# A change to a kernel

A Trainium2 kernel in raw Bass. Each change is traced through the code before it is run; then its result is given, and at the end why.

## The inputs

From the reference program:

~~~python
kernel_name = 'mk_audio_tower_d2_tok_audfeat1024_r4_a8d014'
~~~

The reference program's inputs, by name, type and shape:

~~~text
x: float32 [64, 32, 125]
L0_tok_W: float32 [256, 512]
L0_attn_W_qkv: float32 [256, 4096]
L0_attn_W_out: float32 [2048, 256]
L0_ffn_router_w: float32 [256, 8]
L0_ffn_w1: float32 [8, 256, 704]
L0_ffn_v1: float32 [8, 256, 704]
L0_ffn_w2: float32 [8, 704, 256]
L0_ffn_bias: float32 [256]
L1_attn_w_attn: float32 [256, 768]
L1_attn_b_attn: float32 [768]
L1_attn_la_attn: float32 [256, 16]
L1_attn_lb_attn: float32 [16, 768]
L1_attn_w_proj: float32 [256, 256]
L1_attn_b_proj: float32 [256]
L1_attn_la_proj: float32 [256, 16]
L1_attn_lb_proj: float32 [16, 256]
L1_attn_kv_scale: float32 []
L1_attn_kv_zero_point: float32 []
L1_ffn_W1: float32 [1024, 256]
L1_ffn_b1: float32 [1024]
L1_ffn_W2: float32 [256, 1024]
L1_ffn_b2: float32 [256]
~~~

## The kernel

This version passes the check below. Parts that the changes do not touch are left out, as marked.

~~~python
from contextlib import ExitStack
import concourse.bass as bass
from concourse import mybir
F32 = mybir.dt.float32
BF16 = mybir.dt.bfloat16
I32 = mybir.dt.int32
U32 = mybir.dt.uint32
ALU = mybir.AluOpType
ACT = mybir.ActivationFunctionType
AX = mybir.AxisListType
RMAX = bass.bass_isa.ReduceOp.max
P = 128
B, S, D = 64, 15, 256
T = B * S
NC = 2
TC = T // NC
GRP = 4 * S
# ... lines 18 to 20 left out
NT = T // 120
DK = D // P
# ... lines 23 to 25 left out
NE, F = 8, 704
# ... lines 27 to 29 left out
MAGIC = 1.5 * 2.0 ** 23
TOPK = 2
NH1, HD1 = 16, 16
NU = NT // 2
LORA, LORA_SCALE = 16, 2.0
H1 = 1024
HM = H1 // P
HALF = P // 2
NHALF = (TOPK * T) // HALF + NE
NSLOT = NHALF // 2
FH = F // 2
TT = 120
# ... lines 42 to 44 left out
def build(nc, a, out):
    ctx = ExitStack()
    with ctx:
        def sb(name, shape, dt=F32):
            return ctx.enter_context(nc.sbuf_tensor(name, shape, dt))
        def sem(name):
            return ctx.enter_context(nc.semaphore(name))
        ps = ctx.enter_context(nc.psum_tensor("ps", [P, 8, 512], F32))
# ... lines 53 to 56 left out
        ident = sb("ident", [P, P])
# ... lines 58 to 63 left out
        arena = sb("arena", [P, 12352])
        def cut(n0, n):
            return arena[:, n0:n0 + n]
# ... lines 67 to 84 left out
        ys = nc.dram_tensor("ys", (TOPK * T + NSLOT * P, D), F32, kind="Internal").ap()
# ... lines 86 to 90 left out
        y_sb = cut(6016, 512).rearrange("p (b d) -> p b d", b=2)
        y_got = cut(6528, 4096).rearrange("p (n t d) -> p n t d", n=TOPK, t=NT)
        up_b = cut(6528, DK * 2 * F).rearrange("p (k n) -> p k n", k=DK)
        down_b = hn_flat[:, 0:6 * D]
        def small(n0, n, rows=TT):
# ... lines 96 to 116 left out
        row_work = cut(5760, 2 * NSLOT).rearrange("p (n s) -> p n s", n=2)
        left = small(1206, 64).rearrange("p (t e) -> p t e", t=NT)
        row_hot = cut(3072, TOPK * NT * P // 2).bitcast(BF16).rearrange("p (i r) -> p i r", i=TOPK * NT)
        tile_hot = cut(4608, TOPK * NT * 5 * NSLOT // 2).bitcast(BF16).rearrange("p (i w s) -> p i w s", i=TOPK * NT, w=5)
# ... lines 121 to 127 stand in the diff
        expert_of = sb("expert_of", [1, NHALF], I32)
        router = sb("router", [P, DK, NE])
        ROUTE_COLS = TT + NE + NE * NE + NHALF + TOPK * NT + P
        route_const = cut(7808, ROUTE_COLS)[0:TT]
        dump_row = cut(7808 + ROUTE_COLS, NSLOT)
        before = route_const[:, 0:TT]
# ... lines 134 to 137 left out
        choice_no = half_no[:, 0:TOPK * NT]
        token_no = route_const[:, TT + NE + 64 + NHALF:TT + NE + 64 + NHALF + 1]
        row_no = route_const[:, TT + NE + 64 + NHALF + 16:ROUTE_COLS]
        ones = sb("ones", [TT, TT], BF16)
# ... lines 142 to 152 stand in the diff
        q1 = lay(0, 4096).rearrange("p (f s m) -> p f s m", f=DK, s=B)
        q1_sets = lay(0, 4096).rearrange("p (f s r q) -> p f s r q", f=DK, s=B, r=2)
        k1 = lay(4096, 7680).rearrange("p (j f t) -> p j f t", j=4, f=DK)
# ... lines 156 to 161 stand in the diff
        blocks1_parts = [lay(25856, 2048), cut(7680, 2048)]
        blocks1 = [part.rearrange("p (i m) -> p i m", i=16) for part in blocks1_parts]
        blocks1_rows = [part.rearrange("p (n k) -> p n k", k=GP) for part in blocks1_parts]
        oT1 = cut(512, 1920).rearrange("p (f t) -> p f t", f=DK)
        w_up = lay(28160, 2048)
        w_down = lay(30208, 2048)
        w_up_q = lay(32256, 1024).bitcast(BF16).rearrange("p (k n) -> p k n", k=DK)
        w_down_q = lay(33280, 1024).bitcast(BF16).rearrange("p (k n) -> p k n", k=HM)
# ... lines 170 to 177 stand in the diff
        hid_q = lay(12864, 3840).bitcast(BF16).rearrange("p (m t) -> p m t", m=HM)
        x_m = lay(18048, 1920).rearrange("p (k t) -> p k t", k=DK)
        out_sb = lay(20000, 1920).rearrange("p (k t) -> p k t", k=DK)
        tok_in, x_late_in = [sem(f"tok_in{k}") for k in range(KT_TOK // 2)], sem("x_late_in")
        pe_in, ident_in, mask0_in = sem("pe_in"), sem("ident_in"), sem("mask0_in")
        wqkv_in, wout_in, expert_in = sem("wqkv_in"), sem("wout_in"), sem("expert_in")
# ... lines 184 to 197 left out
        route_in, route_const_in, rows_stored = sem("route_in"), sem("route_const_in"), sem("rows_stored")
        logits_done, rows_turned, rows_copied = sem("logits_done"), sem("rows_turned"), sem("rows_copied")
# ... lines 200 to 205 left out
        x_loaded, y_stored = ([sem(f"{name}{b}") for b in range(2)] for name in ("x_loaded", "y_stored"))
        x_turned, x_copied = sem("x_turned"), sem("x_copied")
        up_done, gelu_done, hid_set = sem("up_done"), sem("gelu_done"), sem("hid_set")
        hid_turned, hidT_a, hidT_b = sem("hid_turned"), sem("hidT_a"), sem("hidT_b")
        down_done, y_copied = sem("down_done"), sem("y_copied")
        up_staged, down_staged = sem("up_staged"), sem("down_staged")
        got = [sem(f"got{c}") for c in range(NC)]
# ... lines 213 to 218 stand in the diff
            sem("proj1_done"), sem("qk1_copied"), sem("k1_step"), sem("k1_set"))
        v1_done, v1_biased, v1_step, v1_copied = sem("v1_done"), sem("v1_biased"), sem("v1_step"), sem("v1_copied")
        inv_set = sem("inv_set")
# ... lines 222 to 235 left out
        y_mixed, y_turned, h_moe = sem("y_mixed"), sem("y_turned"), sem("h_moe")
# ... lines 237 to 242 left out
        def bank(b, n=TC):
            return ps[:, b, 0:n]
# ... lines 245 to 257 left out
        def keep_warm(pe, n, b=7):
            for _ in range(n):
                pe.matmul(bank(b, P), mean_w[:, :], mean_w[:, :], start=True, stop=True)
# ... lines 261 to 309 left out
        def _(sp):
# ... lines 311 to 316 left out
            sp.dma_start(ident[:, :], a["identity"]).then_inc(ident_in, 16)
            sp.dma_start(mask0, a["mask0"]).then_inc(mask0_in, 16)
            sp.dma_start(w_out, a["w_out"][0]).then_inc(wout_in, 16)
# ... lines 320 to 325 stand in the diff
            def next_weights(i):
                sp.wait_ge(qk_done, 6 * i)
                sp.dma_start(w_qkv, a["w_qkv"][i]).then_inc(wqkv_in, 16)
            next_weights(1)
            sp.dma_start(experts[:, 1, :], a["experts"][1]).then_inc(expert_in, 16)
            with sp.Fori(2, NPAIR) as i:
# ... lines 332 to 335 left out
                sp.dma_start(experts[:, i, :], a["experts"][i]).then_inc(expert_in, 16)
            next_out_weights(NPAIR - 1)
# ... lines 338 to 357 stand in the diff
                    sp.dma_start(y_got[0:TT, n, 4 * c:4 * c + 4, :],
                                 ys[r0:r0 + TC, :].rearrange("(t p) d -> p t d", p=TT)).then_inc(got[c], 16)
            sp.wait_ge(down_done, NSLOT)
# ... lines 361 to 363 left out
            for c in range(NC):
                for m in range(DK):
                    sp.wait_ge(final[c], m + 1)
                    sp.dma_start(out[:, m, c * TC:(c + 1) * TC], out_sb[:, m, c * TC:(c + 1) * TC]).then_inc(out_done, 16)
            sp.wait_ge(out_done, 16 * NC * DK)
        @block.tensor
        def _(pe):
# ... lines 371 to 524 left out
            pe.matmul(pos, ones[:, :], chosen[:, NT, :].unsqueeze(1).broadcast_to([TT, NT + 1, NE]),
                      start=True, stop=False, skip_group_check=True)
            for t in range(NT):
                pe.matmul(pos[:, t + 1:NT + 1, :], ones[:, :],
                          chosen[:, t, :].unsqueeze(1).broadcast_to([TT, NT - t, NE]),
# ... lines 530 to 536 stand in the diff
                        pe.wait_ge(hot_set, i // NT + 1)
                    mm = pe.matmul(out, row_hot[0:TT, i, :],
                                   tile_hot[0:TT, i, columns, :].rearrange("p w s -> p (w s)"),
# ... lines 540 to 546 stand in the diff
            def turn_rows(u, b):
                pe.wait_ge(x_loaded[b], 16 * u + 16)
                for k in range(DK):
                    mm = pe.transpose(ps[:, 7, k * P:(k + 1) * P], x_in_sb[:, b, k * P:(k + 1) * P], ident[:, :])
                mm.then_inc(x_turned, 1)
            def up(t, b, e, banks, both=True):
                if both:
                    pe.wait_ge(up_staged, 2 * t + banks[0] // 2 + 1)
                for j in banks:
# ... lines 556 to 562 left out
                    mm.then_inc(up_done, 1)
# ... lines 564 to 576 left out
            def down(t, b, first=False, both=True):
# ... lines 578 to 592 left out
                mm.then_inc(down_done, 1)
# ... lines 594 to 605 left out
                if at > 0:
                    down(t - 1, 1 - b, at == 1)
# ... lines 608 to 613 stand in the diff
                expert_tile(u, 0)
                expert_tile(u, 1)
# ... lines 616 to 638 stand in the diff
            ln_pe_var(pe, 2, 0)
            keep_warm(pe, 4, 0)
# ... lines 641 to 652 left out
            def values1(c):
# ... lines 654 to 656 left out
                for t in range(4 * c, 4 * c + 4):
                    for k in range(DK):
                        mm = pe.matmul(ps[:, value_bank(t // 2), (t % 2) * D:(t % 2 + 1) * D],
                                       hn[:, k, 2 * t:2 * t + 2, :], w_att[:, k, 2 * D:3 * D],
                                       start=(k == 0), stop=(k == DK - 1))
                    if t % 2:
                        mm.then_inc(v1_done, 1)
# ... lines 664 to 670 stand in the diff
                pe.wait_ge(k1_half, c + 1)
                pe.wait_ge(k1_set, c + 1)
                pe.matmul(bank(u).rearrange("p (n k) -> p n k", k=S), ident_b[:, :],
                          mask1_b.unsqueeze(1).broadcast_to([P, 2 * NH1, S]), start=True, stop=False,
                          skip_group_check=True)
                for g in range(4):
                    for f in range(DK):
                        for i in range(4):
                            seq = (4 * u + g) * 4 + i
                            at = (g * DK + f) * GRP
                            mm = pe.matmul(ps[32 * i:32 * i + 32, u, at:at + GRP].rearrange("p (j k) -> p j k", j=4),
                                           q1[:, f, seq, :], k1[:, :, f, seq * S:(seq + 1) * S], start=False, stop=True,
                                           skip_group_check=True)
# ... lines 684 to 789 left out
        def _(act):
# ... lines 791 to 797 left out
            def copy_qk(i, c, first, banks):
                for n in range(3):
# ... lines 800 to 804 left out
                    else:
                        act.activation(qT[:, c * GC:(c + 1) * GC, n - 1, 0:GRP],
                                       bank(banks[n]).rearrange("p (g q) -> p g q", g=GC), ACT.Copy,
                                       scale=HD0 ** -0.5).then_inc(qk_copied, 1)
# ... lines 809 to 819 left out
            def copy_values(i, first):
# ... lines 821 to 823 left out
                for half in range(2):
                    for r in range(2):
                        ins = act.activation(
# ... lines 827 to 855 left out
            def copy_rows(c):
                for n in range(2 * c, 2 * c + 2):
                    act.wait_ge(rows_turned, n + 1)
                    act.activation(hn_rows[0:TT, 2 * n:2 * n + 2, :], ps[0:TT, n, :], ACT.Copy).then_inc(rows_copied, 1)
            ln_act_square(act, 1, 0)
            ln_act_sqrt(act, 1, 0)
            ln_act_square(act, 1, 1)
# ... lines 863 to 868 stand in the diff
            copy_rows(1)
            def copy_x(t, b):
                act.wait_ge(x_turned, t + 1)
                act.activation(x_T[:, b, :, :], bank(7, D), ACT.Copy).then_inc(x_copied, 1)
            def stage_down(t, at=2):
                e = act.value_load(expert_of[0:1, bass.ds(2 * t + 1, 1)], min_val=0, max_val=NE - 1)
                if at > 1:
                    act.wait_ge(down_done, t)
                act.activation(down_b, experts[:, e, W2_AT:W2_AT + 6 * D], ACT.Copy).then_inc(down_staged, 1)
            def expert_tile(t, b, at=2):
                for j in range(2):
                    act.wait_ge(up_done, 4 * t + j + 1)
                    act.activation(hid[:, b, j * FH:(j + 1) * FH], bank(j, FH), ACT.Gelu).then_inc(gelu_done, 1)
# ... lines 882 to 884 left out
                if at != 3:
                    copy_x(t + 1, 1 - b)
# ... lines 887 to 892 stand in the diff
            expert_tile(0, 0, at=0)
            expert_tile(1, 1, at=1)
            with act.Fori(1, NSLOT // 2) as u:
                expert_tile(2 * u, 0)
                expert_tile(2 * u + 1, 1)
# ... lines 898 to 903 stand in the diff
                ln_act_sqrt(act, 2, c)
            def copy_k1(c):
                for i in range(2):
                    act.wait_ge(proj1_done, 4 * c + i + 1)
                    act.activation(kq[:, c, i, :], bank(i if c == 0 else 5 + 2 * i), ACT.Relu,
                                   bias=b_k[:, i:i + 1], scale=inv_scale).then_inc(qk1_copied, 1)
            def copy_q1(c):
                if c == 0:
                    act.wait_ge(lay_zeroed, 1)
                for i in range(2):
# ... lines 914 to 922 stand in the diff
                act.activation(k1[:, 3, :, c * TC:(c + 1) * TC], kq[:, c, :, :], ACT.Copy,
# ... lines 924 to 930 stand in the diff
                            v1B[64 * r:64 * r + 64, GC * c + half:GC * (c + 1):2, :, HD1 * r:HD1 * (r + 1)],
                            v1[64 * half:64 * half + 64, 4 * c:4 * c + 4, :]
                            .rearrange("p t (n r d) -> p t n r d", r=2, d=HD1)[:, :, :, r, :], ACT.Identity,
                            bias=minus_zero[64 * half:64 * half + 64])
# ... lines 935 to 938 left out
            def copy_probs1(u):
                for n in range(4) if u < NU - 1 else (0, 2):
# ... lines 941 to 943 left out
                    act.activation(pT1_banks[:, u % 2, n, :], ps[:, turn_bank(u, n), :], ACT.Copy).then_inc(pt1_copied, 1)
            def copy_out1(u):
                act.wait_ge(pv1_done, u + 1)
                act.activation(oT1[:, :, u * 4 * GRP:(u + 1) * 4 * GRP],
# ... lines 948 to 954 stand in the diff
            copy_k1(1)
# ... lines 956 to 981 left out
            for c in range(NC):
                act.activation(x_m[:, :, c * TC:(c + 1) * TC], hn_dense[:, :, c * TC:(c + 1) * TC], ACT.Copy,
                               bias=MAGIC, scale=q_stat[:, 28:29]).then_inc(x_rounded, 1)
            for m in range(HM):
                act.wait_ge(up1_done, m + 1)
                act.activation(hid1[:, m, :].rearrange("p (c t) -> p c t", c=NC),
                               ps[:, 2 * (m % 4):2 * (m % 4) + 2, 0:TC], ACT.Gelu, bias=b_up[:, m:m + 1],
                               scale=q_stat[:, 20:21]).then_inc(hid1_set, 1)
            act.wait_ge(hid_inv, 1)
            for n in range(HM):
                c, m = n // 4, n % 4 * 2
                part = hid1[:, m:m + 2, c * TC:(c + 1) * TC]
# ... lines 994 to 1000 left out
        def _(dve):
# ... lines 1002 to 1017 left out
            def rows(c):
# ... lines 1019 to 1104 left out
            for n in range(TOPK):
                rest = left if n else prob
# ... lines 1107 to 1138 left out
            for n in range(TOPK):
                dve.tensor_tensor(row_hot[0:TT, n * NT:(n + 1) * NT, :], over(slot_row[:, n * NT:(n + 1) * NT], 2, [TT, NT, P]),
                                  over(row_no, 1, [TT, NT, P]), ALU.is_equal).then_inc(hot_set, 1)
# ... lines 1142 to 1155 left out
            for w in range(3):
                i = dve.tensor_tensor(tile_hot[0:TT, :, 2 + w, :], tile_is[0:TT], over(gate_parts[:, w, :], 2, hot), ALU.mult)
            i.then_inc(gate_hot_set, 1)
            step(dve.tensor_scalar(empty, number, 0.0, None, ALU.is_equal))
# ... lines 1160 to 1166 stand in the diff
                                             ALU.add, ALU.add).then_inc(h_moe, 1)
            def gate_values(t, b):
                for j in range(2):
                    dve.wait_ge(gelu_done, 2 * t + j + 1)
                    dve.wait_ge(up_done, 4 * t + j + 3)
                    part = hid[:, b, j * FH:(j + 1) * FH]
                    dve.tensor_tensor(part, bank(2 + j, FH), part, ALU.mult).then_inc(hid_set, 1)
            def copy_turned(t, b):
                dve.wait_ge(hid_turned, 2 * t + 2)
                dve.tensor_copy(hid_T[:, b, 4, :], ps[:, 5, 0:P])
                dve.tensor_copy(hid_T[0:F - 5 * P, b, 5, :], ps[0:F - 5 * P, 5, P:2 * P]).then_inc(hidT_b, 1)
            def copy_y(u, b, first=False):
                dve.wait_ge(down_done, 2 * u + b + 1)
                if not first:
                    dve.wait_ge(y_stored[b], 16 * u)
                dve.tensor_scalar(y_sb[:, b, :], bank(6, D), slot_gate[:, bass.ds(2 * u + b, 1)], None, ALU.mult)\
                    .then_inc(y_copied, 1)
            def stage_up(t, part, e, first=False):
                if not first:
                    dve.wait_ge(up_done, 4 * t - 2 + 2 * part)
                dve.tensor_copy(up_b[:, :, part * F:(part + 1) * F],
                                experts[:, e, 0:DK * 2 * F].rearrange("p (k n) -> p k n", k=DK)
                                [:, :, part * F:(part + 1) * F]).then_inc(up_staged, 1)
            def second_expert(t):
                return dve.value_load(expert_of[0:1, bass.ds(2 * t + 1, 1)], min_val=0, max_val=NE - 1)
            def expert_tile(u, b, at=2):
# ... lines 1193 to 1198 left out
                gate_values(t, b)
                if at != 3:
# ... lines 1201 to 1206 stand in the diff
            e = second_expert(0)
            for part in range(2):
                stage_up(0, part, e, first=True)
            dve.wait_ge(gates_turned, 1)
            dve.memset(hid_T[HALF:P, :, 5, :], 0.0)
            dve.tensor_copy(slot_gate[:, :], ps[:, 5, 0:NSLOT]).then_inc(gates_set, 1)
            for n in range(1, 3):
                dve.wait_ge(gates_set, n)
                dve.tensor_tensor(slot_gate[:, :], slot_gate[:, :], ps[:, 5, n * NSLOT:(n + 1) * NSLOT],
# ... lines 1216 to 1254 stand in the diff
                ln_dve_invert(dve, 2, c)
                ln_dve_scale(dve, 2, c)
            def keys1(c):
                part = kq[:, c, :, :]
                dve.wait_ge(qk1_copied, 4 * c + 2)
                dve.tensor_scalar(part, part, 255.0, MAGIC, ALU.min, ALU.add).then_inc(k1_step, 1)
                dve.wait_ge(k1_step, 2 * c + 1)
                dve.tensor_scalar(part, part, MAGIC, kv_zero, ALU.subtract, ALU.subtract).then_inc(k1_step, 1)
                dve.wait_ge(k1_step, 2 * c + 2)
                for j in range(3):
                    ins = dve.tensor_scalar(k1[:, j, :, c * TC:(c + 1) * TC], part, quarter[:, j:j + 1], None, ALU.mult)
                ins.then_inc(k1_half, 1)
            def bias_values1(c):
                for n in range(2 * c, 2 * c + 2):
                    dve.wait_ge(v1_done, n + 1)
                    dve.scalar_tensor_tensor(v1[:, 2 * n:2 * n + 2, :],
                                             ps[:, value_bank(n), :].rearrange("p (t n) -> p t n", t=2), inv_scale,
                                             b_v_levels.unsqueeze(1).broadcast_to([P, 2, D]),
                                             ALU.mult, ALU.add).then_inc(v1_biased, 1)
            def values1(c):
                part = v1[:, 4 * c:4 * c + 4, :]
# ... lines 1276 to 1278 left out
                dve.tensor_scalar(part, part, MAGIC + 255.0, MAGIC, ALU.min, ALU.subtract).then_inc(v1_step, 1)
            def stats1(u, n):
                return stat1[:, u, n, :].unsqueeze(2).broadcast_to([P, 2 * NH1, S])
            def less_max1(u):
                rows = sc1[:, u, :, :]
# ... lines 1284 to 1287 left out
                dve.tensor_tensor(rows, scored, stats1(u, 0), ALU.subtract).then_inc(s1_less, 1)
            def sums1(u):
                dve.wait_ge(exp1_done, u + 1)
                dve.tensor_reduce(stat1[:, u, 1, :], sc1[:, u, :, :], AX.X, ALU.add).then_inc(sum1_done, 1)
                dve.wait_ge(sum1_done, u + 1)
                dve.reciprocal(stat1[:, u, 2, :], stat1[:, u, 1, :]).then_inc(rec1_done, 1)
            def place_probs1(u):
                dve.wait_ge(t1_done, 4 * u - 4)
                dve.wait_ge(rec1_done, u + 1)
                for i in range(place_split(u)):
                    rows = slice(32 * i, 32 * i + 32)
# ... lines 1299 to 1305 stand in the diff
            dve.wait_ge(b_v_set, 1)
            less_max1(0)
# ... lines 1308 to 1328 left out
            def add_out1(c):
                for m in range(DK):
                    dve.wait_ge(out1_done, 2 * c + m + 1)
                    part = h[:, m, c * TC:(c + 1) * TC]
# ... lines 1333 to 1386 left out
            for c in range(NC):
                part = x_q[:, :, c * TC:(c + 1) * TC]
# ... lines 1389 to 1403 left out
            def clip_low(n):
                c, m = n // 4, n % 4 * 2
                dve.wait_ge(hid_rounded, n + 1)
                dve.tensor_scalar(hid_q[:, m:m + 2, c * TC:(c + 1) * TC], hid1[:, m:m + 2, c * TC:(c + 1) * TC],
                                  MAGIC, q_stat[:, 54:55], ALU.subtract, ALU.max).then_inc(hid_clipped, 1)
            def clip_high(n):
                c, m = n // 4, n % 4 * 2
                part = hid_q[:, m:m + 2, c * TC:(c + 1) * TC]
                dve.wait_ge(hid_clipped, n + 1)
                dve.tensor_scalar(part, part, q_stat[:, 55:56], None, ALU.min).then_inc(hid_q_set, 1)
# ... lines 1414 to 1419 left out
            for m in range(DK):
                dve.wait_ge(down1_done, DK + m + 1)
                dve.scalar_tensor_tensor(out_sb[:, m, TC:T], bank(2 + m), q_stat[:, 21:22], h[:, m, TC:T],
                                         ALU.mult, ALU.add).then_inc(final[1], 1)
# ... lines 1424 to 1429 stand in the diff
            pool.memset(qT[:, :, :, GRP:GP], 0.0).then_inc(q_zeroed, 1)
            pool.wait_ge(hn_set, 2)
            pool.memset(sc[:, :, :, :, GRP:GP], 0.0).then_inc(blocks_zeroed, 1)
            def normalise(i, c):
                n = 2 * i + c
                pool.wait_ge(rec_done, n + 1)
                part = sc[:, c, :, :, 0:GRP].rearrange("p g r k -> p (g r) k")
                pool.tensor_tensor(part, part, stat0[:, c, 2, :].unsqueeze(2).broadcast_to([P, 2 * GC, GRP]),
                                   ALU.mult).then_inc(prob_set, 1)
# ... lines 1439 to 1441 left out
            def load_rows(t):
                pool.indirect_dma_start(
                    out=x_in_sb[:, t % 2, :], out_offset=None, in_=hs,
                    in_offset=bass.IndirectOffsetOnAxis(ap=row_in[:, t:t + 1], axis=0)).then_inc(x_loaded[t % 2], 16)
            def store_rows(t):
                pool.wait_ge(y_copied, t + 1)
                pool.indirect_dma_start(
                    out=ys, out_offset=bass.IndirectOffsetOnAxis(ap=row_out[:, t:t + 1], axis=0),
                    in_=y_sb[:, t % 2, :], in_offset=None).then_inc(y_stored[t % 2], 16)
            pool.wait_ge(route_const_in, 32)
            pool.tensor_copy(before_b, before).then_inc(before_set, 1)
            pool.wait_ge(rows_stored, 16 * NC)
            pool.wait_ge(rows_in_set, 1)
# ... lines 1455 to 1479 stand in the diff
                    ins = pool.tensor_tensor(blocks1_rows[u % 2][rows, :, S * i:S * i + S], sc1[rows, u, :, :],
                                             stat1[rows, u, 2, :].unsqueeze(2).broadcast_to([32, 2 * NH1, S]), ALU.mult)
                ins.then_inc(prob1_low, 1)
# ... lines 1483 to 1488 left out
            for c in range(NC):
                pool.wait_ge(ln_xc_set, 2 * 3 + c + 1)
                for m in range(DK):
                    part = h[:, m, c * TC:(c + 1) * TC]
                    pool.tensor_scalar(part, part, b_down[:, m:m + 1], None, ALU.add).then_inc(h_biased, 1)
# ... lines 1494 to 1497 left out
            for m in range(DK):
                pool.wait_ge(out_scaled, m + 1)
                part = out_sb[:, m, 0:TC]
# ... lines 1501 to 1521 left out
def layer1_masks():
    import numpy as np
# ... lines 1524 to 1530 stand in the diff
    from concourse.bass_utils import run_bass_kernel_spmd as run
    v = {k: np.asarray(x) for k, x in inputs.items()}
# ... lines 1533 to 1536 left out
    arrays = {
# ... lines 1538 to 1557 left out
    row = np.concatenate([NE - r8, (r8[None, :] <= r8[:, None]).ravel(),
                          np.arange(NHALF)]).astype(np.float32)
    arrays["route_const"] = np.concatenate([
        (r120[:, None] < r120[None, :]).astype(np.float32), np.tile(row, (TT, 1)),
# ... lines 1562 to 1567 stand in the diff
                                     v["L1_attn_lb_proj"]], axis=1)
    arrays["small1"] = np.concatenate([
        v["L1_attn_b_attn"][0:2 * D].reshape(4, P).T, v["L1_attn_b_proj"].reshape(DK, P).T,
# ... lines 1571 to 1587 left out
    got = r.results[0]["out_dram"]
    return got.transpose(2, 1, 0).reshape(B, S, D)
~~~

## The check

Each version is built for the chip and then run in the instruction-level simulator with its race detector on. The run must end, and the outputs must be finite and agree with the reference within bounds. A version can fail by a data race, a semaphore race, a deadlock, NaN or inf, wrong values, a read of memory that it has not written, or a refusal by the build. The simulator fills memory that was never written with NaN and refuses most reads of bytes that still belong to an earlier tile.

## Change 1, to the kernel above

~~~diff
--- before.py
+++ after.py
@@ -121,7 +121,12 @@
         tile_is = cut(5376, TOPK * NT * NSLOT // 2).bitcast(BF16).rearrange("p (i s) -> p i s", i=TOPK * NT)
         gate_parts = cut(5632, 24).bitcast(BF16).rearrange("p (w i) -> p w i", w=3)[0:TT]
         gate_left = cut(5664, 16)[0:TT]
-        before_b = cut(10880, TT // 2).bitcast(BF16)[0:TT]
+        before_b = cut(10400, TT // 2).bitcast(BF16)[0:TT]
+        last_hot = sb("last_hot", [P, 2, T], BF16)
+        zeros = sb("zeros", [P, D])
+        token_row = cut(9344, T)
+        y_parts = [cut(2048, 384).bitcast(BF16).rearrange("p (w d) -> p w d", w=3),
+                   cut(3400, 384).bitcast(BF16).rearrange("p (w d) -> p w d", w=3)]
         row_in = sb("row_in", [P, NSLOT], U32)
         row_out = sb("row_out", [P, NSLOT], U32)
         slot_gate = sb("slot_gate", [P, NSLOT])
@@ -142,11 +147,14 @@
         moe_bias = sb("moe_bias", [P, DK])
         w_att = cut(10624, 1536).rearrange("p (k n) -> p k n", k=DK)
         w_proj = cut(0, 512).rearrange("p (k n) -> p k n", k=DK)
-        lora_att_a, lora_att_b = arena[0:LORA, 512:768], arena[0:LORA, 768:1536]
-        lora_proj_a, lora_proj_b = arena[0:LORA, 1536:1792], arena[0:LORA, 1792:2048]
-        small1 = cut(12160, 37)
+        w_proj_raw = cut(9856, 512).rearrange("p (k n) -> p k n", k=DK)
+        lora = cut(8256, 1536)[0:LORA]
+        lora_att_a, lora_att_b = lora[:, 0:256], lora[:, 256:1024]
+        lora_proj_a, lora_proj_b = lora[:, 1024:1280], lora[:, 1280:1536]
+        small1 = cut(12160, 39)
         b_qk, b_proj, b_up, b_down = small1[:, 0:4], small1[:, 4:6], small1[:, 6:14], small1[:, 14:16]
         kv_scale, kv_zero, quarter, mask1 = small1[:, 16:17], small1[:, 17:18], small1[:, 18:22], small1[:, 22:37]
+        half = small1[:, 37:39]
         wide = experts[:, :, :].rearrange("p e n -> p (e n)")
         def lay(n0, n):
             return wide[:, n0:n0 + n]
@@ -156,6 +164,7 @@
         kq = lay(11776, 1920).rearrange("p (c f t) -> p c f t", c=NC, f=DK)
         v1 = lay(13696, 2048).rearrange("p (t n) -> p t n", t=NT)
         v1B = lay(15744, 4096).rearrange("p (g n d) -> p g n d", g=NG, n=NH1 // 2)
+        v1B_flat = lay(15744, 4096)
         sc1 = lay(19840, 1920).rearrange("p (u n k) -> p u n k", u=NU, k=S)
         pT1 = lay(21760, 4096).rearrange("p (b i s r q) -> p b i s r q", b=2, i=16, s=4, r=2)
         pT1_banks = lay(21760, 4096).rearrange("p (b n m) -> p b n m", b=2, n=4)
@@ -170,8 +179,8 @@
         stat1 = cut(2432, 384).rearrange("p (u s n) -> p u s n", u=NU, s=3)
         q_stat = lay(34496, 64)
         b_v, b_v_levels = cut(2816, 256), cut(3072, 256)
-        inv_scale, q_scale, minus_zero = cut(3328, 1), cut(3329, 1), cut(3330, 1)
-        b_q, b_k = cut(3331, 2), cut(3333, 2)
+        inv_scale, minus_zero, q_scale = cut(3328, 1), cut(3330, 1), cut(3344, 2)
+        b_q, b_k = cut(3346, 4).rearrange("p (f r) -> p f r", f=DK), cut(3333, 2)
         mask1_b = cut(3336, 8).bitcast(BF16)[:, 0:S]
         hid1 = lay(4096, 7680).rearrange("p (m t) -> p m t", m=HM)
         x_q = lay(11904, 960).bitcast(BF16).rearrange("p (k t) -> p k t", k=DK)
@@ -213,6 +222,10 @@
         att1_in, small1_in, bv_in, ffn1_in = sem("att1_in"), sem("small1_in"), sem("bv_in"), sem("ffn1_in")
         lora_done, lora_added, lay_zeroed = sem("lora_done"), sem("lora_added"), sem("lay_zeroed")
         late_zeroed = sem("late_zeroed")
+        zeros_set, ys_zeroed, token_in, last_hot_set = (
+            sem("zeros_set"), sem("ys_zeroed"), sem("token_in"), sem("last_hot_set"))
+        y_left = sem("y_left")
+        y_split, lora_scaled, v_zeroed = sem("y_split"), sem("lora_scaled"), sem("v_zeroed")
         b_v_set, mask1_set, ident_b_set, pt1_copied_late = (
             sem("b_v_set"), sem("mask1_set"), sem("ident_b_set"), sem("pt1_copied_late"))
         proj1_done, qk1_copied, k1_step, k1_set = (
@@ -320,6 +333,9 @@
             sp.dma_start(router[:, :, :], a["router"]).then_inc(route_in, 16)
             sp.dma_start(moe_bias[:, :], a["moe_bias"]).then_inc(route_in, 16)
             sp.dma_start(experts[:, 0, :], a["experts"][0]).then_inc(expert_in, 16)
+            sp.wait_ge(zeros_set, 1)
+            sp.dma_start(ys[0:TOPK * T, :].rearrange("(t p) d -> p t d", p=TT),
+                         zeros[0:TT, :].unsqueeze(1).broadcast_to([TT, TOPK * NT, D])).then_inc(ys_zeroed, 16)
             def next_out_weights(i):
                 sp.wait_ge(wo_done, 4 * i)
                 sp.dma_start(w_out, a["w_out"][i]).then_inc(wout_in, 16)
@@ -338,20 +354,20 @@
             sp.wait_ge(wo_done, 4 * NPAIR)
             sp.dma_start(route_const, a["route_const"]).then_inc(route_const_in, 16)
             sp.dma_start(dump_row, a["dump_row"]).then_inc(route_const_in, 16)
+            sp.dma_start(lora, a["lora"]).then_inc(att1_in, 16)
+            sp.dma_start(w_att, a["w_att"]).then_inc(att1_in, 16)
+            sp.dma_start(cut(9856, 512), a["w_proj"]).then_inc(att1_in, 16)
             for c in range(NC):
                 sp.wait_ge(rows_copied, 2 * (c + 1))
                 sp.dma_start(hs[c * TC:(c + 1) * TC, :].rearrange("(t p) d -> p t d", p=TT),
                              hn_rows[0:TT, 4 * c:4 * c + 4, :]).then_inc(rows_stored, 16)
-            sp.wait_ge(expert_in, 16 * NE)
+            sp.wait_ge(lora_added, 6)
+            sp.dma_start(token_row, a["token_row"]).then_inc(token_in, 16)
+            sp.dma_start(small1, a["small1"]).then_inc(small1_in, 16)
+            sp.wait_ge(last_hot_set, 2)
+            sp.wait_ge(up_done, 4 * (NSLOT - 1))
             for b in range(2):
-                sp.wait_ge(x_loaded[b], 16)
-            sp.wait_ge(rows_stored, 16 * NC)
-            sp.dma_start(w_att, a["w_att"]).then_inc(att1_in, 16)
-            sp.dma_start(cut(0, 512), a["w_proj"]).then_inc(att1_in, 16)
-            sp.dma_start(arena[0:LORA, 512:2048], a["lora"]).then_inc(att1_in, 16)
-            sp.dma_start(small1, a["small1"]).then_inc(small1_in, 16)
-            for b in range(2):
-                sp.wait_ge(y_stored[b], 16 * ((NSLOT + 1 - b) // 2))
+                sp.wait_ge(y_stored[b], 16 * ((NSLOT - 1 - b) // 2))
             for c in range(NC):
                 for n in range(TOPK):
                     r0 = n * T + c * TC
@@ -530,7 +546,22 @@
                           start=False, stop=False, skip_group_check=True)
             mm = pe.matmul(pos, before_b, chosen, start=False, stop=True, skip_group_check=True)
             mm.then_inc(count_done, 1)
-            keep_warm(pe, 14)
+            pe.wait_ge(att1_in, 48)
+            pe.wait_ge(lora_scaled, 2)
+            pe.wait_ge(rows_copied, 4)
+            def fold_att(k, n):
+                pe.matmul(ps[:, 2 * k + n, 0:384], ident[:, :], w_att[:, k, n * 384:(n + 1) * 384],
+                          start=True, stop=False)
+                pe.matmul(ps[:, 2 * k + n, 0:384], lora_att_a[:, k * P:(k + 1) * P],
+                          lora_att_b[:, n * 384:(n + 1) * 384], start=False, stop=True).then_inc(lora_done, 1)
+            def fold_proj(k):
+                pe.matmul(ps[:, 4, k * D:(k + 1) * D], ident[:, :], w_proj_raw[:, k, :], start=True, stop=False)
+                pe.matmul(ps[:, 4, k * D:(k + 1) * D], lora_proj_a[:, k * P:(k + 1) * P], lora_proj_b,
+                          start=False, stop=True).then_inc(lora_done, 1)
+            fold_att(0, 0)
+            fold_att(0, 1)
+            fold_att(1, 0)
+            keep_warm(pe, 2)
             def to_slots(columns, out):
                 for i in range(TOPK * NT):
                     if i % NT == 0:
@@ -540,7 +571,9 @@
                                    start=(i == 0), stop=(i == TOPK * NT - 1))
                 return mm
             to_slots(slice(0, 2), ps[:, 6, 0:2 * NSLOT]).then_inc(turned_to_slots, 1)
-            keep_warm(pe, 8)
+            fold_att(1, 1)
+            fold_proj(0)
+            fold_proj(1)
             pe.wait_ge(gate_hot_set, 1)
             to_slots(slice(2, 5), ps[:, 5, 0:3 * NSLOT]).then_inc(gates_turned, 1)
             keep_warm(pe, 10)
@@ -608,6 +641,7 @@
             pe.wait_ge(experts_set, 1)
             pe.wait_ge(expert_in, 16 * NE)
             turn_rows(0, 0)
+            pe.wait_ge(lora_added, 6)
             expert_tile(0, 0, at=0)
             expert_tile(0, 1, at=1)
             with pe.Fori(1, NSLOT // 2) as u:
@@ -616,23 +650,23 @@
             expert_tile(NSLOT // 2, 0, at=3)
             turn_hidden(NSLOT - 1, 0)
             down(NSLOT - 1, 0, both=False)
-            pe.wait_ge(att1_in, 48)
-            for k in range(DK):
-                for n in range(2):
-                    pe.matmul(ps[:, 2 * k + n, 0:384], lora_att_a[:, k * P:(k + 1) * P],
-                              lora_att_b[:, n * 384:(n + 1) * 384], start=True, stop=True)
-                mm = pe.matmul(bank(4 + k, D), lora_proj_a[:, k * P:(k + 1) * P], lora_proj_b, start=True, stop=True)
-            mm.then_inc(lora_done, 1)
-            keep_warm(pe, 16)
-            pe.wait_ge(lora_added, 1)
-            for t in range(NT):
-                if t == 4:
-                    keep_warm(pe, 8)
-                pe.wait_ge(y_mixed, t + 1)
+            def add_rows(c):
+                pe.wait_ge(y_mixed, 4 * c + 4)
+                pe.wait_ge(hid_set, 2 * NSLOT)
                 for m in range(DK):
-                    mm = pe.transpose(ps[:, 2 * (t // 4) + m, (t % 4) * TT:(t % 4 + 1) * TT],
-                                      y_got[0:TT, 0, t, m * P:(m + 1) * P], ident[0:TT, 0:TT])
+                    for t in range(4 * c, 4 * c + 4):
+                        pe.matmul(ps[:, 2 * c + m, (t % 4) * TT:(t % 4 + 1) * TT], y_got[0:TT, 0, t, m * P:(m + 1) * P],
+                                  ident[0:TT, 0:TT], start=True, stop=False, skip_group_check=True)
+                for n, rows in enumerate((P, HALF)):
+                    for w in range(3):
+                        pe.wait_ge(y_split, 3 * n + w + 1)
+                        for m in range(DK):
+                            mm = pe.matmul(bank(2 * c + m), y_parts[n][0:rows, w, m * P:(m + 1) * P],
+                                           last_hot[0:rows, n, c * TC:(c + 1) * TC], start=False,
+                                           stop=(n == 1 and w == 2), skip_group_check=True)
                 mm.then_inc(y_turned, 1)
+            for c in range(NC):
+                add_rows(c)
             for c in range(NC):
                 ln_pe(pe, 2, c, h_after_moe)
             keep_warm(pe, 4, 0)
@@ -664,7 +698,7 @@
             def scores1(u):
                 c = u // 2
                 if u == 0:
-                    pe.wait_ge(lay_zeroed, 3)
+                    pe.wait_ge(lay_zeroed, 5)
                     pe.wait_ge(mask1_set, 1)
                     pe.wait_ge(ident_b_set, 1)
                 pe.wait_ge(qk1_copied, 4 * c + 4)
@@ -863,6 +897,9 @@
             ln_act_sqrt(act, 1, 1)
             load_table(act, ACT.Exp)
             copy_rows(0)
+            act.wait_ge(att1_in, 48)
+            act.activation(lora_att_a, lora_att_a, ACT.Copy, scale=LORA_SCALE).then_inc(lora_scaled, 1)
+            act.activation(lora_proj_a, lora_proj_a, ACT.Copy, scale=LORA_SCALE).then_inc(lora_scaled, 1)
             act.wait_ge(route_step, LOGITS_LESS)
             act.activation(prob, prob, ACT.Exp).then_inc(route_exp, 1)
             load_table(act, ACT.Gelu)
@@ -887,6 +924,14 @@
             def copy_hidden(t, b):
                 act.wait_ge(hid_turned, 2 * t + 1)
                 act.activation(hid_T[:, b, 0:4, :], ps[:, 4, :], ACT.Copy).then_inc(hidT_a, 1)
+            for i in range(4):
+                k, n = i // 2, i % 2
+                act.wait_ge(lora_done, i + 1)
+                act.activation(w_att[:, k, n * 384:(n + 1) * 384], ps[:, i, 0:384], ACT.Copy).then_inc(lora_added, 1)
+            act.wait_ge(rows_stored, 16 * NC)
+            for k in range(DK):
+                act.wait_ge(lora_done, 5 + k)
+                act.activation(w_proj[:, k, :], ps[:, 4, k * D:(k + 1) * D], ACT.Copy).then_inc(lora_added, 1)
             act.wait_ge(experts_set, 1)
             act.wait_ge(expert_in, 16 * NE)
             copy_x(0, 0)
@@ -898,6 +943,10 @@
             expert_tile(NSLOT - 1, 0, at=3)
             copy_hidden(NSLOT - 1, 0)
             load_table(act, ACT.Sqrt)
+            act.wait_ge(down_done, NSLOT)
+            for n in range(4):
+                act.activation(v1B_flat[:, n * 1024:(n + 1) * 1024].rearrange("p (r d) -> p r d", d=D),
+                               zeros[:, :].unsqueeze(1).broadcast_to([P, 4, D]), ACT.Copy).then_inc(v_zeroed, 1)
             for c in range(NC):
                 ln_act_square(act, 2, c)
             for c in range(NC):
@@ -914,9 +963,8 @@
                     act.wait_ge(proj1_done, 4 * c + i + 3)
                     src = bank(2 + i if c == 0 else 5 + 2 * i).rearrange("p (s q) -> p s q", q=S)
                     for r in range(2):
-                        half = slice(64 * r, 64 * r + 64)
-                        ins = act.activation(q1_sets[half, i, 32 * c:32 * c + 32, r, 0:S], src[half], ACT.Identity,
-                                             bias=b_q[half, i:i + 1], scale=q_scale[half])
+                        ins = act.activation(q1_sets[:, i, 32 * c:32 * c + 32, r, 0:S], src, ACT.Identity,
+                                             bias=b_q[:, i, r:r + 1], scale=q_scale[:, r:r + 1])
                     ins.then_inc(qk1_copied, 1)
             def part_keys1(c):
                 act.wait_ge(k1_step, 2 * c + 2)
@@ -924,7 +972,7 @@
                                scale=quarter[:, 3:4]).then_inc(k1_set, 1)
             def copy_values1(c):
                 act.wait_ge(v1_step, 2 * c + 2)
-                act.wait_ge(lay_zeroed, 2)
+                act.wait_ge(v_zeroed, 4)
                 for half in range(2):
                     for r in range(2):
                         i = act.activation(
@@ -948,7 +996,7 @@
                                bank(6 + u % 2).rearrange("p (f t) -> p f t", f=DK), ACT.Copy,
                                scale=kv_scale).then_inc(ot1_copied, 1)
             load_table(act, ACT.Exp)
-            act.wait_ge(inv_set, 5)
+            act.wait_ge(inv_set, 6)
             copy_k1(0)
             copy_q1(0)
             part_keys1(0)
@@ -1160,7 +1208,7 @@
             step(dve.tensor_tensor(empty, empty, dump_row, ALU.mult))
             dve.scalar_tensor_tensor(row_out[:, :], number, -1.0, empty, ALU.add, ALU.add).then_inc(rows_out_set, 1)
             def add_moe(c):
-                dve.wait_ge(y_turned, 4 * c + 4)
+                dve.wait_ge(y_turned, c + 1)
                 for m in range(DK):
                     part = h[:, m, c * TC:(c + 1) * TC]
                     dve.scalar_tensor_tensor(part, bank(2 * c + m), moe_bias[:, m:m + 1], part,
@@ -1201,6 +1249,7 @@
                     stage_up(t + 1, 1, e)
                 if at > 0:
                     copy_y(u + b - 1, 1 - b, at == 1)
+            dve.wait_ge(lora_done, 6)
             dve.wait_ge(experts_set, 1)
             dve.wait_ge(rows_out_set, 1)
             dve.wait_ge(expert_in, 16 * NE)
@@ -1216,39 +1265,54 @@
                                   ALU.add).then_inc(gates_set, 1)
             dve.wait_ge(gates_set, 3)
             expert_tile(0, 0, at=0)
+            dve.wait_ge(token_in, 16)
+            for n in range(2):
+                t = NSLOT - 2 + n
+                dve.tensor_scalar(last_hot[:, n, :], token_row, row_work[:, 0, t:t + 1], None, ALU.is_equal)\
+                    .then_inc(last_hot_set, 1)
             expert_tile(0, 1, at=1)
             expert_tile(1, 0, at=1)
             expert_tile(1, 1)
             with dve.Fori(2, NSLOT // 2) as u:
                 expert_tile(u, 0)
                 expert_tile(u, 1)
+            def split_y(n, b):
+                rest, parts = y_sb[:, b, :], y_parts[n]
+                dve.wait_ge(x_turned, NSLOT)
+                dve.wait_ge(hid_turned, 2 * NSLOT - 2 + 2 * n)
+                dve.wait_ge(y_copied, NSLOT - 1 + n)
+                dve.tensor_copy(parts[:, 0, :], rest).then_inc(y_split, 1)
+                dve.wait_ge(y_split, 3 * n + 1)
+                dve.tensor_tensor(rest, rest, parts[:, 0, :], ALU.subtract).then_inc(y_left, 1)
+                dve.wait_ge(y_left, 2 * n + 1)
+                dve.tensor_copy(parts[:, 1, :], rest).then_inc(y_split, 1)
+                dve.wait_ge(y_split, 3 * n + 2)
+                dve.tensor_tensor(parts[:, 2, :], rest, parts[:, 1, :], ALU.subtract).then_inc(y_split, 1)
+            def mix(c):
+                dve.wait_ge(got[c], 16 * TOPK)
+                for t in range(4 * c, 4 * c + 4):
+                    row = y_got[0:TT, 0, t, :]
+                    dve.tensor_tensor(row, row, y_got[0:TT, 1, t, :], ALU.add).then_inc(y_mixed, 1)
             expert_tile(NSLOT // 2, 0, at=3)
+            split_y(0, 1)
             copy_turned(NSLOT - 1, 0)
+            mix(0)
             copy_y(NSLOT // 2, 0)
-            dve.wait_ge(lora_done, 1)
-            for k in range(DK):
-                for n in range(2):
-                    part = w_att[:, k, n * 384:(n + 1) * 384]
-                    dve.scalar_tensor_tensor(part, ps[:, 2 * k + n, 0:384], LORA_SCALE, part, ALU.mult, ALU.add)
-                i = dve.scalar_tensor_tensor(w_proj[:, k, :], bank(4 + k, D), LORA_SCALE, w_proj[:, k, :],
-                                             ALU.mult, ALU.add)
-            i.then_inc(lora_added, 1)
+            split_y(1, 0)
             dve.wait_ge(small1_in, 16)
             dve.wait_ge(down_done, NSLOT)
             dve.memset(hn[:, :, :, GRP:GP], 0.0)
+            mix(1)
             dve.reciprocal(inv_scale, kv_scale).then_inc(inv_set, 1)
-            dve.tensor_scalar(q_scale, kv_scale, HD1 ** -0.5, None, ALU.mult).then_inc(inv_set, 1)
+            dve.tensor_scalar(q_scale, half, kv_scale, HD1 ** -0.5, ALU.mult, ALU.mult).then_inc(inv_set, 1)
             dve.tensor_scalar(minus_zero, kv_zero, -1.0, None, ALU.mult).then_inc(inv_set, 1)
             dve.wait_ge(inv_set, 3)
-            dve.tensor_scalar(b_q, b_qk[:, 0:2], q_scale, None, ALU.mult).then_inc(inv_set, 1)
+            for f in range(DK):
+                dve.tensor_scalar(b_q[:, f, :], q_scale, b_qk[:, f:f + 1], None, ALU.mult).then_inc(inv_set, 1)
             dve.tensor_scalar(b_k, b_qk[:, 2:4], inv_scale, kv_zero, ALU.mult, ALU.add).then_inc(inv_set, 1)
             dve.tensor_copy(mask1_b, mask1).then_inc(mask1_set, 1)
-            for t in range(NT):
-                dve.wait_ge(got[t // 4], 16 * TOPK)
-                row = y_got[0:TT, 0, t, :]
-                dve.tensor_tensor(row, row, y_got[0:TT, 1, t, :], ALU.add).then_inc(y_mixed, 1)
-                if t % 4 == 3:
-                    add_moe(t // 4)
+            for c in range(NC):
+                add_moe(c)
             for c in range(NC):
                 ln_dve_center(dve, 2, c, h_after_moe)
             for c in range(NC):
@@ -1299,7 +1363,7 @@
                     ins = dve.tensor_tensor(blocks1_rows[u % 2][rows, :, S * i:S * i + S], sc1[rows, u, :, :],
                                             stats1(u, 2)[rows], ALU.mult)
                 ins.then_inc(prob1_set, 1)
-            dve.wait_ge(inv_set, 5)
+            dve.wait_ge(inv_set, 6)
             keys1(0)
             dve.wait_ge(bv_in, 16)
             dve.tensor_scalar(b_v_levels, b_v, inv_scale, kv_zero, ALU.mult, ALU.add).then_inc(b_v_set, 1)
@@ -1424,6 +1488,7 @@
         @block.gpsimd
         def _(pool):
             pool.memset(ones[:, :], 1.0).then_inc(ones_set, 1)
+            pool.memset(zeros[:, :], 0.0).then_inc(zeros_set, 1)
             pool.wait_ge(ident_in, 16)
             pool.tensor_copy(ident_b[:, :], ident[:, :]).then_inc(ident_b_set, 1)
             pool.wait_ge(tok_done, DK * NC)
@@ -1455,25 +1520,25 @@
             load_rows(0)
             load_rows(1)
             pool.wait_ge(rows_out_set, 1)
+            pool.wait_ge(ys_zeroed, 16)
             for t in range(2, NSLOT):
                 pool.wait_ge(x_turned, t - 1)
                 load_rows(t)
                 if t > 2:
                     store_rows(t - 3)
             store_rows(NSLOT - 3)
-            store_rows(NSLOT - 2)
-            store_rows(NSLOT - 1)
             pool.wait_ge(down_done, NSLOT)
-            pool.memset(q1, 0.0).then_inc(lay_zeroed, 1)
-            pool.memset(v1B, 0.0).then_inc(lay_zeroed, 1)
-            pool.memset(blocks1[0], 0.0).then_inc(lay_zeroed, 1)
-            pool.wait_ge(y_turned, NT)
-            pool.memset(blocks1[1], 0.0).then_inc(late_zeroed, 1)
+            pool.memset(q1_sets[:, :, :, :, S:16], 0.0).then_inc(lay_zeroed, 1)
+            for n in range(4):
+                pool.memset(blocks1_parts[0][:, n * 512:(n + 1) * 512], 0.0).then_inc(lay_zeroed, 1)
+            pool.wait_ge(y_turned, NC)
+            for n in range(4):
+                pool.memset(blocks1_parts[1][:, n * 512:(n + 1) * 512], 0.0).then_inc(late_zeroed, 1)
             def place_probs1(u):
                 if u > 1:
                     pool.wait_ge(t1_done, 4 * u - 4)
                 else:
-                    pool.wait_ge(late_zeroed, 1)
+                    pool.wait_ge(late_zeroed, 4)
                 pool.wait_ge(rec1_done, u + 1)
                 for i in range(place_split(u), 4):
                     rows = slice(32 * i, 32 * i + 32)
@@ -1524,7 +1589,9 @@
     q, k = np.arange(P) % 16, np.arange(S)
     m = np.where(q[:, None] >= k[None, :], np.float32(0), np.float32(-1e30)).astype(np.float32)
     of4 = (np.arange(P) // HD1) % 4
-    return np.concatenate([(of4[:, None] == np.arange(4)[None, :]).astype(np.float32), m], axis=1)
+    of2 = np.arange(P) // HALF
+    return np.concatenate([(of4[:, None] == np.arange(4)[None, :]).astype(np.float32), m,
+                           (of2[:, None] == np.arange(2)[None, :]).astype(np.float32)], axis=1)
 def kernel(**inputs):
     import numpy as np
     import concourse.bacc as bacc
@@ -1562,6 +1629,7 @@
         (1 + TT * np.arange(TOPK * NT)[None, :] + r120[:, None]).astype(np.float32),
         np.tile(np.arange(P, dtype=np.float32), (TT, 1))], axis=1)
     arrays["dump_row"] = (1 + TOPK * T + P * np.arange(NSLOT)[None, :] + np.arange(P)[:, None]).astype(np.float32)
+    arrays["token_row"] = np.tile(np.arange(T, dtype=np.float32), (P, 1))
     arrays["w_att"] = v["L1_attn_w_attn"].reshape(DK, P, 3 * D).transpose(1, 0, 2)
     arrays["w_proj"] = v["L1_attn_w_proj"].reshape(DK, P, D).transpose(1, 0, 2).reshape(P, DK * D)
     arrays["lora"] = np.concatenate([v["L1_attn_la_attn"].T, v["L1_attn_lb_attn"], v["L1_attn_la_proj"].T,
~~~

### Trace

1. The diff in order.
 - Cuts: `before_b` moves to 10400. New names include `last_hot`, `zeros`, `token_row` (9344..10304), `y_parts` (2048..2432 and 3400..3784), `w_proj_raw` (9856..10368) and `lora` (8256..9792). `small1` grows to 39 columns.
 - Attention constants: `q_scale` is [P,2] at 3344, and `b_q` is four columns at 3346. Seven semaphores are new.
 - SP: zero-fills `ys`; loads `lora`, `w_att` and raw `w_proj` early; loads `token_row`; waits for fewer stores before `y_got`.
 - PE: `fold_att` and `fold_proj` use banks 0 to 4; `add_rows` replaces the transposes in banks 0 to 3.
 - ACT: scales LoRA A, evacuates the folds, zeroes `v1B`, and uses full-partition `q1` copies.
 - DVE: `last_hot`, `split_y`, `mix`, and the new `inv_set` count of 6.
 - Pool: drops two stores and splits its memsets.
 - Host: two columns of `half`, plus `token_row`.

2. Constants: T = 960, TC = 480, NT = 8, NHALF = 38, NSLOT = 19, ROUTE_COLS = 374. Route constants occupy 7808..8182, `dump_row` 8182..8201, `lora` 8256..9792, raw projection 9856..10368, `before_b` 10400..10460, `w_att` 10624..12160, and `small1` 12160..12199 of 12352. These are disjoint. Earlier tenants named in lines 67 to 84 are left out.

3. `up_b` spans 6528..9344 and overlaps `lora`. Can staging destroy it? DVE has `dve.wait_ge(lora_done, 6)` before its first `stage_up`, and the sixth increment follows the last PE read. `token_row` overlaps `lora` and `w_proj_raw`; SP waits `lora_added` 6, which ACT reaches after `lora_done` 6. Both overlaps are closed.

4. `y_got` spans 6528..10624, over `up_b` and `token_row`. SP waits `last_hot_set` 2, `up_done` 72, and stores of 16·9 and 16·8. Pool now stores t = 0..16: nine even and eight odd, so the counts fit. If tile 17's DVE body stages `up_b` for tile 18, that precedes `copy_y` of tile 16 on the FIFO DVE queue, whose store SP awaits. Whether tile 18 itself reads `up_b` lies in left-out lines; its `down` has `both=False`.

5. Could the zero-fill land after a store? Pool waits `ys_zeroed` 16 before its first `store_rows`. `zeros` is filled by Pool and SP waits `zeros_set`. Rows belonging to slots 17 and 18 therefore read as zero and are supplied later by `add_rows`.

6. Is there a cycle around the folds? PE waits `att1_in` 48, `lora_scaled` 2 and `rows_copied` 4. SP issues the three loads before waiting for row copies. ACT runs `copy_rows(0)`, scales LoRA A, then runs the exponent and `copy_rows(1)`. None of those waits needs a fold. `lora_added` 6 needs the folds and `rows_stored` 32, which SP supplies earlier. No cycle shows.

7. Folding arithmetic: the identity matmul has `start=True, stop=False` over [P,384], then the LoRA product adds over the same columns with `start=False`. A is already doubled. Each attention fold has its own bank 0 to 3, so the sum is right.

8. `fold_proj(0)` and `fold_proj(1)` share bank 4, at columns 0..256 and 256..512. The second start clears bits over the bank but not data, and the first sum is complete. ACT, however, does `act.wait_ge(lora_done, 5 + k)`: at 5 it may read bank 4 while PE writes the other half for k = 1. Does anything order them? `rows_stored` says nothing about the second fold. The Trainium skill's page "PSUM — Partial Sum Buffer" says a TensorE write and a ScalarE read of one bank and quadrant collide even at disjoint columns. This is a possible bank conflict. The bytes differ, so it counts only where banks are compared and the times meet.

9. The constants and zeroing. `inv_set` receives 1, 1, 1, then two from the `b_q` loop, then one: 6, as both readers wait. `half` is host columns 37 and 38, so `q1` gets zeros in the unselected 64 partitions. The `v1B` copies give four increments and their reader waits 4. `lay_zeroed` gets 1 + 4 = 5. These agree. The columns `S:16` are zeroed by Pool and the others written by ACT.

10. `split_y`: `y_split` reaches 3 for n = 0 and 6 for n = 1; `y_left` reaches 1 and 2. The three bf16 parts rebuild y through `last_hot`. The scale of `row_work[:, 0, t]` is set in left-out lines, so its match with the zero-based `token_row` stays undecided. The placement of `hid` beside `y_parts` is also left out.

11. `add_rows(0)`, m = 0. The old transposes needed no accumulation. Now bank 0 receives four matmuls, each `start=True, stop=False`, at columns 0..120, 120..240, 240..360 and 360..480. Afterwards six matmuls cover columns 0..480 with `start=False`. Are the first values still marked as written?

12. The written-bits by hand on bank 0, all four quadrants, since M = 128:
 - t = 0 clears the bank's bits, writes 0..120 and sets those.
 - t = 1 clears all of bank 0 again, including 0..120, and sets 120..240.
 - t = 2 leaves only 240..360 set.
 - t = 3 leaves only 360..480 set.
 
 The same PSUM page states that a start clears the whole 2 KiB bank over the written quadrants, leaving data, and that a later matmul without it overwrites where a bit is clear.

13. The first part matmul (n = 0, w = 0) therefore overwrites columns 0..360 with `y_parts[0]` times `last_hot`, and adds only in 360..480. The other five then add normally. For tokens 0..359 the mixed `y_got` rows vanish, leaving only contributions of slots 17 and 18, zero for most tokens. Banks 1, 2 and 3 follow the same pattern, so tokens 480..839 lose theirs as well: 720 of 960. `skip_group_check=True` silences the group test and does not alter the bits.

14. Does anything restore the lost rows? `add_moe` reads `bank(2 * c + m)` after `y_turned` reaches c + 1 and adds it to `h` with `moe_bias`. No other line adds `y_got`. The expert output is dropped from three quarters of the tokens, finite but far from the reference.

15. Ranking: the loss in steps 12 to 14 happens on every schedule. The bank 4 overlap of step 8 comes earlier in program time but depends on timing and on how conflicts are judged. The forecast is a run that ends with finite, wrong outputs, with a bank conflict as the second possibility.

Verdict before the run: it gives wrong values (chance of passing: 9 in 100).

### Result

The version failed with a data race.

~~~text
PsumBankConflict: PSUM bank conflict (core 0): Activation READ(ps) and the earlier PE WRITE(ps) both use PSUM bank 4, partitions 0-31, and nothing orders them: the earlier instruction is PE instruction #1607 and engine Activation is only synchronized with PE instructions through #1606.
Prior Instruction I-871 :  PE Matmult out=[dt.float32@ps_set+2304:[[4096, 128], [1, 256]]] in=[dt.float32@arena_set+10112:[[12352, 128], [1, 256]], dt.float32@ident_set:[[128, 128], [1, 128]]] start_tensor_calc=True stop_tensor_calc=False tile_size=(128, 128) tile_position=(0, 0) 
Current Instruction I-2612 : ACT Activation wait:S[lora_done]>=5 out=[dt.float32@arena_set:[[12352, 128], [1, 256]]] in=[dt.float32@ps_set+2048:[[4096, 128], [1, 256]], 0, 1, 0] func=ActivationFunctionType.Copy  update:S[lora_added]++1
~~~

## Trying a fix

Step 8 found it: at `lora_done` 5, ACT I-2612 reads bank 4 at 2048, while PE I-871, instruction #1607, writes offset 2304. ACT is synchronized only through #1606. The read needs the sixth increment. The patch also mends the written-bits loss of steps 11 to 13.

~~~diff
--- before.py
+++ after.py
@@ -652,17 +652,18 @@
             down(NSLOT - 1, 0, both=False)
             def add_rows(c):
-                pe.wait_ge(y_mixed, 4 * c + 4)
                 pe.wait_ge(hid_set, 2 * NSLOT)
-                for m in range(DK):
-                    for t in range(4 * c, 4 * c + 4):
-                        pe.matmul(ps[:, 2 * c + m, (t % 4) * TT:(t % 4 + 1) * TT], y_got[0:TT, 0, t, m * P:(m + 1) * P],
-                                  ident[0:TT, 0:TT], start=True, stop=False, skip_group_check=True)
                 for n, rows in enumerate((P, HALF)):
                     for w in range(3):
                         pe.wait_ge(y_split, 3 * n + w + 1)
                         for m in range(DK):
-                            mm = pe.matmul(bank(2 * c + m), y_parts[n][0:rows, w, m * P:(m + 1) * P],
-                                           last_hot[0:rows, n, c * TC:(c + 1) * TC], start=False,
-                                           stop=(n == 1 and w == 2), skip_group_check=True)
+                            pe.matmul(bank(2 * c + m), y_parts[n][0:rows, w, m * P:(m + 1) * P],
+                                      last_hot[0:rows, n, c * TC:(c + 1) * TC],
+                                      start=(n == 0 and w == 0), stop=False, skip_group_check=True)
+                pe.wait_ge(y_mixed, 4 * c + 4)
+                for m in range(DK):
+                    for t in range(4 * c, 4 * c + 4):
+                        mm = pe.matmul(ps[:, 2 * c + m, (t % 4) * TT:(t % 4 + 1) * TT],
+                                       y_got[0:TT, 0, t, m * P:(m + 1) * P], ident[0:TT, 0:TT],
+                                       start=False, stop=(t % 4 == 3), skip_group_check=True)
                 mm.then_inc(y_turned, 1)
             for c in range(NC):
@@ -931,5 +932,5 @@
             act.wait_ge(rows_stored, 16 * NC)
             for k in range(DK):
-                act.wait_ge(lora_done, 5 + k)
+                act.wait_ge(lora_done, 6)
                 act.activation(w_proj[:, k, :], ps[:, 4, k * D:(k + 1) * D], ACT.Copy).then_inc(lora_added, 1)
             act.wait_ge(experts_set, 1)
~~~

`lora_done` 6 follows both writes to bank 4, and PE reaches it without waiting for ACT's fold copies. In `add_rows` one start per bank now covers all 480 columns, and everything after it adds. The `y_split` and `y_mixed` increments come from DVE without needing `y_turned`, so no cycle should arise. What remains is the left-out scale of `row_work`, the layout beside `y_parts`, and any later race that the first message hid. Chance of passing: 72 in 100.

The patched version deadlocked.

~~~text
DeadlockException: Deadlock detected!
simulate(): machine quiescent with 52 timeline(s) still parked — deadlock:
  core 0 I-136: parked on SemWait { wait: SyncWait { sync_type: semaphore, id: 249, ant_name: Some("final0"), wait_mode: sem_ge_imm, wait_value: Some(1), wait_reg: None }, receive_overhead_ns: 0 }
  core 0 I-1712: parked on DeviceAcquire { device: Engine { engine: PE, component: WAIT_STAGE }, role: OTHER, parts: DeviceParts { mask: 65535, mode: 0 } }
  core 0 I-1712: parked on SemWait { wait: SyncWait { sync_type: semaphore, id: 194, ant_name: Some("y_split"), wait_mode: sem_ge_imm, wait_value: Some(5), wait_reg: None }, receive_overhead_ns: 29 }
  core 0 I-1713: parked on DeviceAcquire { device: Engine { engine: PE, component: WAIT_STAGE }, role: OTHER, parts: DeviceParts { mask: 65535, mode: 0 } }
[cut]
~~~

### A second try, on top of the first

The conflict on bank 4 is gone; another fault of the change that it hid now shows. In the lines printed before the cut, PE I-1712 waits for `y_split` 5 and the output waits for `final0` 1. Each `split_y` call increments `y_left` once: the calls for n = 0 and n = 1 bring it to 1 and 2. Yet `dve.wait_ge(y_left, 2 * n + 1)` asks for 1 and then 3. DVE issues the fourth `y_split` increment in the second call, passes its wait for 4, subtracts, and stops at `y_left` 3, so the fifth never comes. Step 10 counted the increments but not this threshold. The repair must ask for n + 1. The other `split_y` thresholds recount correctly: `y_split` 1, 2, 4, 5, `x_turned` 19, `hid_turned` 36 and 38, `y_copied` 18 and 19.

~~~diff
--- before.py
+++ after.py
@@ -1286,5 +1286,5 @@
                 dve.wait_ge(y_split, 3 * n + 1)
                 dve.tensor_tensor(rest, rest, parts[:, 0, :], ALU.subtract).then_inc(y_left, 1)
-                dve.wait_ge(y_left, 2 * n + 1)
+                dve.wait_ge(y_left, n + 1)
                 dve.tensor_copy(parts[:, 1, :], rest).then_inc(y_split, 1)
                 dve.wait_ge(y_split, 3 * n + 2)
~~~

The wait becomes 1 and 2, exactly what the subtractions supply, and still orders each in-place write before the copy that reads it. `y_split` can then reach 6, DVE goes on to `mix(1)`, and PE finishes both `add_rows` calls. No increment or space changes. Code after this point runs for the first time, so a race in the layer 1 setup or a mismatch of `row_work` with `token_row` could still show. Chance of passing: 77 in 100.

The patched version passed the check.

The runs confirm that the bank 4 conflict and the hang at `y_left` are gone; the patched version was not run on a chip. The patch cures both and keeps the change. The reordered `add_rows` hunk was never tested alone, so it is not proven. It gives up the overlap of the identity matmuls of `add_rows(0)` with `split_y(1, 0)`, since they now follow `y_split` 6. The first forecast's "no cycle should arise" checked no `y_left` threshold. The printed code shows no other place to mend.

## Why change 1 failed

The rule for the first fault is in the Trainium skill's "PSUM — Partial Sum Buffer": two engines must be kept apart by bank and quadrant, even at disjoint columns. The starting kernel used `bank(4 + k, D)`, one bank per k, and DVE waited for the last product.

The second fault breaks a rule of counting: a wait for at least a count passes only if the increments that can come before it reach that count. The starting kernel had no `split_y`, so nothing waited on `y_left`.

A chip can be harmed too: that page reports an error status and wrong reads when such accesses overlap. Whether they overlap in this kernel is not run.

The trace in hindsight. Step 8 found the exact pair, then let it count only where "the times meet". Step 15 ranked it second as one that "depends on timing". The checker asks whether anything orders the accesses; the wait at 5 shows nothing does.

Step 10 says that `y_split` reaches 6 for n = 1, which is false in the failing version. It wrote "`y_left` reaches 1 and 2" without comparing them with the waits for 1 and 3. The deadlock after the first try bears this out. So step 15's forecast of a run that ends was unreachable even without the race. The loss also cannot reach `h` as step 14 describes, because `add_rows(0)` never raises `y_turned` in that version. Step 1 also miscounts: eight semaphores are new, not seven.

The written-bits fault of steps 11 to 14 follows from the skill page and the code. No run reached its output: both tries already carried the reordered `add_rows`, and the patched version agrees with the reference with it in place. What the check would say of the old order was not shown.

To carry over. When a change packs two results into one PSUM bank and a shared quadrant, order a reader on another engine against both writes, not just the one to its own columns. Either the reader waits for the later write, or the later write waits for the reader. For each new semaphore, compare the value of every wait, at every argument it is called with, with the increments that can come before it.
